# A change to a kernel

A Trainium2 kernel in Tile for eight cores. Each change is traced through the code before it is run; then its result is given, and at the end why.

## The inputs

From the reference program:

~~~python
kernel_name = 'mk_decoder_preln_d1_seqx_r8_586054'
~~~

The reference program's inputs, by name, type and shape, before any split over the cores:

~~~text
x: bfloat16 [1, 1024, 128]
ctx_1024: bfloat16 [1, 6404, 128]
L0_attn_W_dq: bfloat16 [128, 32]
L0_attn_W_uq: bfloat16 [32, 128]
L0_attn_W_dkv: bfloat16 [128, 32]
L0_attn_W_uk: bfloat16 [32, 128]
L0_attn_W_uv: bfloat16 [32, 128]
L0_attn_W_o: bfloat16 [128, 128]
L0_xattn_Wq: bfloat16 [128, 16, 8]
L0_xattn_Wk: bfloat16 [128, 16, 8]
L0_xattn_Wv: bfloat16 [128, 16, 8]
L0_xattn_Wo: bfloat16 [16, 8, 128]
L0_ffn_w_gate: bfloat16 [384, 128]
L0_ffn_w_up: bfloat16 [384, 128]
L0_ffn_w_down: bfloat16 [128, 384]
~~~

## The kernel

This version passes the check below. Parts that the changes do not touch are left out, as marked.

~~~python
import math
import ml_dtypes
import numpy as np
import concourse.bass as bass
from concourse import mybir
F32 = mybir.dt.float32
BF16 = mybir.dt.bfloat16
ALU = mybir.AluOpType
ACTF = mybir.ActivationFunctionType
AX = mybir.AxisListType
NEG = -1.0e30
MAGIC = 1.5 * 2.0**23
def input_shard_spec():
    return {}
def _const_tables():
    p = np.arange(128)
    ident = np.eye(128, dtype=np.float32)
    cent = np.eye(128, dtype=np.float32) - 1.0 / 128.0
    delta32 = np.zeros((128, 2, 4, 16), np.float32)
    e16 = np.zeros((128, 4, 16), np.float32)
    for r in range(128):
        delta32[r, (r % 32) // 16, :, r % 16] = 1.0
# ... lines 23 to 29 left out
    for r in range(128):
        for g in range(8):
            if r // 32 == g // 2 and r % 32 < 4:
                vsel[r, g] = 1.0
    tab = np.concatenate(
# ... lines 35 to 37 left out
    for c in range(8):
        i32 = (p % 32)[:, None]
        core[c, :, :256] = np.where(np.arange(256)[None, :] > 8 * i32 + c, NEG, 0.0)
        core[c, :, 256:] = np.where(
            (np.arange(128)[None, :] > 8 * i32 + c) & (i32 < 16), NEG, 0.0
        )
    f32 = np.concatenate([ident, bd, bd * (8.0 ** -0.5)], axis=1).astype(np.float32)
    return tab.astype(ml_dtypes.bfloat16), core.astype(ml_dtypes.bfloat16), f32
def kernel(tc, ins, outs):
    nc = tc.nc
    V, A, T, G = nc.vector, nc.scalar, nc.tensor, nc.gpsimd
# ... lines 49 to 57 left out
    PAD = {mybir.EngineType.PE, mybir.EngineType.Activation, mybir.EngineType.DVE}
    groups = [list(range(8))]
    PC = 3 * 128 + 3 * 8 * 17
    def sync_after(inst, target):
        tc.add_manual_dep(
            inst.ins,
            target.ins.name,
            mybir.DependencyInfo(mybir.DependencyClass.Sync, mybir.DependencyReason.DATA),
            reason="pair the row tiles",
        )
    with contextlib.ExitStack() as es:
# ... lines 69 to 75 left out
        def ps2(dtype=F32, n=1024):
            return sp.tile([128, n], dtype, tag="S", name="S")
        def pm(dtype=F32, n=512):
            return mp.tile([128, n], dtype, tag="M", name="M")
        xr = x.rearrange("(j p) d -> p j d", p=128)
        xt = cp.tile([128, 8, 128], BF16, name="xt")
        nc.sync.dma_start(out=xt[:, 0:4, :], in_=xr[:, 0:4, :])
        xm = cp.tile([128, 128], BF16, name="xm")
# ... lines 84 to 87 left out
        tab = cp.tile([128, tab_np.shape[1]], BF16, name="tab")
        nc.scalar.dma_start(out=tab[:, 0:256], in_=tab_d[:, 0:256])
        wd = cp.tile([128, 64], BF16, name="wd")
        nc.scalar.dma_start(out=wd[:, 0:32], in_=ins["L0_attn_W_dq"][:, :])
        nc.scalar.dma_start(out=wd[:, 32:64], in_=ins["L0_attn_W_dkv"][:, :])
        wu = cp.tile([64, 3, 128], BF16, name="wu")
        for k, nm in enumerate(("L0_attn_W_uq", "L0_attn_W_uk", "L0_attn_W_uv")):
            G.dma_start(
                out=wu[:, k, :], in_=ins[nm][:, :].unsqueeze(0).broadcast_to([2, 32, 128])
            )
        ctx_o = cp.tile([128, 8, 128], BF16, name="ctx_o")
# ... lines 99 to 102 left out
        wk = cp.tile([128, 128], BF16, name="wk")
        wv = cp.tile([128, 128], BF16, name="wv")
# ... lines 105 to 108 left out
        cm = cp.tile([128, 384], BF16, name="cm")
# ... lines 110 to 114 left out
        cf = cp.tile([128, f32_np.shape[1]], F32, name="cf")
        nc.sync.dma_start(out=cf[:], in_=f32_d[:])
        wq = cp.tile([128, 128], BF16, name="wq")
        wo_s = cp.tile([128, 128], BF16, name="wo_s")
        wo_x = cp.tile([128, 128], BF16, name="wo_x")
        ctx_l = cp.tile([4, 128], BF16, name="ctx_l")
# ... lines 121 to 124 left out
        wg = cp.tile([128, 3, 128], BF16, name="wg")
        nc.sync.dma_start(out=wg[:], in_=ins["L0_ffn_w_gate"].rearrange("(t p) d -> p t d", p=128))
        wup = cp.tile([128, 3, 128], BF16, name="wup")
        nc.sync.dma_start(out=wup[:], in_=ins["L0_ffn_w_up"].rearrange("(t p) d -> p t d", p=128))
        wdn = cp.tile([128, 384], BF16, name="wdn")
# ... lines 130 to 139 left out
        oall = mp.tile([128, 512], F32, tag="O", name="oall")
        wuq4 = cp.tile([64, 4, 4, 4, 8], BF16, name="wuq4")
        L = cp.tile([128, 4, 128], BF16, name="L")
        aT_s = cp.tile([128, 128], BF16, name="aT_s")
        aT_x = cp.tile([128, 128], BF16, name="aT_x")
        wq4 = cp.tile([128, 4, 4, 4, 8], BF16, name="wq4")
        v_self = cp.tile([128, 8, 8, 32], BF16, name="v_self")
        kv_o = cp.tile([128, 2, PC], BF16, name="kv_o")
        kv_c = cp.tile([128, 2 * 128 + 2 * 8 * 17], BF16, name="kv_c")
        kv_all = [cp.tile([128, 8, PC], BF16, name=f"kv_all{k}") for k in range(2)]
        slots = [cp.tile([1, 8, k], F32, name=f"slot{n}") for n, k in enumerate((1, 2, 1, 1))]
        every = cp.tile([128, 8, 128], BF16, name="every")
        ones1 = cp.tile([1, 128], F32, name="ones1")
        inv1 = cp.tile([1, 128], F32, name="inv1")
        floors = cp.tile([1, 4], F32, name="floors")
        zeros = cp.tile([128, 256], BF16, name="zeros")
        warm = cp.tile([128, 1], F32, name="warm")
        pars = [cp.tile([128, k], F32, name=f"par{n}") for n, k in enumerate((1, 2, 1, 1))]
        v_l = cp.tile([128, 8, 32], BF16, name="v_l")
        k_l = cp.tile([128, 32], BF16, name="k_l")
        cl = cp.tile([128, 4, 32], BF16, name="cl")
        qx = cp.tile([128, 2, 256], BF16, name="qx")
        qa = cp.tile([128, 512], BF16, name="qa")
        kmx = cp.tile([128, 6], BF16, name="kmx")
        kmb = cp.tile([128, 4], BF16, name="kmb")
        bnd = cp.tile([128, 2], F32, name="bnd")
        q_st = cp.tile([128, 256], BF16, name="q_st")
        m_st = cp.tile([128, 256], BF16, name="m_st")
        kv_st = cp.tile([128, 2, 384], BF16, name="kv_st")
        k_sts = cp.tile([128, 6, 128], BF16, name="k_sts")
        v_sts = cp.tile([128, 6, 136], BF16, name="v_sts")
        k_st = cp.tile([128, 128], BF16, name="k_st")
        v_st = cp.tile([128, 136], BF16, name="v_st")
        mxp = cp.tile([128, 4, 18], F32, name="mxp")
        mxx = cp.tile([128, 4], F32, name="mxx")
        unsafe = cp.tile([1, 1], mybir.dt.int32, name="unsafe")
# ... lines 176 to 206 left out
        def busy(o_, n, start=False, early=False):
            for _ in range(n):
                T.matmul(
                    out=o_[:, 0:256],
                    lhsT=zeros[:, 0:128],
                    rhs=zeros[:] if early else kh[:, 0:256],
                    start=start,
                    stop=start,
                    skip_group_check=True,
                )
        lnb = cp.tile([128, 2], F32, name="lnb")
        V.memset(lnb[:, 0:1], 1e-5)
        V.memset(lnb[:, 1:2], math.log(8.0**-0.5))
        def ln_stats(tiles, name, scaled=False, between=None):
            n = len(tiles)
            st = wp.tile([128, n, 6], F32, name=name + "_st")
            mv = wp.tile([128, n, 2], F32, name=name + "_mv")
            for k, t_ in enumerate(tiles):
                if k == 4 and between:
                    between()
                V.bn_stats(out=st[:, k, :], in_=t_)
            for k in range(n):
                V.bn_aggr(out=mv[:, k, :], in_=st[:, k, :])
            return mv, ln_rstd(mv, n, name, scaled)
        def ln_rstd(mv, n, name, scaled):
            r = wp.tile([128, n], F32, name=name + "_r")
            l = wp.tile([128, n], F32, name=name + "_l")
            A.activation(out=l[:], in_=mv[:, :, 1], func=ACTF.Ln, bias=lnb[:, 0:1])
            m = n - 1 if scaled else n
            A.activation(out=r[:, 0:m], in_=l[:, 0:m], func=ACTF.Exp, scale=-0.5)
            if scaled:
                A.activation(out=r[:, m:n], in_=l[:, m:n], func=ACTF.Exp, scale=-0.5, bias=lnb[:, 1:2])
            return r
        xT = wp.tile([128, 9, 128], BF16, name="xT")
        cs = wp.tile([128, 9, 32], F32, name="cs")
        cb = wp.tile([128, 9, 64], BF16, name="cb")
        cT = wp.tile([64, 9, 128], BF16, name="cT")
        kh = wp.tile([128, 1024], BF16, name="kh")
        kl = wp.tile([128, 1024], BF16, name="kl")
        qh = wp.tile([128, 512], BF16, name="qh")
        ql = wp.tile([128, 512], BF16, name="ql")
        wc = wp.tile([128, 2, 64], BF16, name="wc")
        SL = ((0, 5), (5, 9))
        SRC = (
# ... lines 251 to 253 left out
        rst = {}
        def q_stats(half, between=None):
            rst[half] = ln_stats(SRC[half], f"ln1{half}", half == 0, between)[1]
        def q_xT(half):
# ... lines 258 to 269 left out
        def q_c(half):
            s0, s1 = SL[half]
            pc = ps2() if half == 0 else oall
            for k in range(s1 - s0):
                wsl = slice(0, 32) if s0 + k == 4 else slice(32, 64)
                o_ = pc[:, 32 * k : 32 * k + 32]
                T.matmul(out=o_, lhsT=xT[:, s0 + k, :], rhs=wc[:, 0, wsl], start=True, stop=False)
                T.matmul(out=o_, lhsT=xT[:, s0 + k, :], rhs=wc[:, 1, wsl], start=False, stop=True)
            return pc
        def q_cs(half, pc):
            s0, s1 = SL[half]
            n = s1 - s0
            if half == 1:
                ev = wp.tile([128, 128], F32, name="cev")
# ... lines 284 to 297 left out
        def q_cT(half):
            s0, s1 = SL[half]
            n = s1 - s0
            pt = ps2(BF16, 2048) if half == 0 else pm(BF16, 1024)
            for k in range(n):
                T.transpose(out=pt[0:64, 128 * k : 128 * k + 128], in_=cb[:, s0 + k, :], identity=ident)
            (A.copy if half == 0 else V.tensor_copy)(out=cT[:, s0:s1, :].rearrange("p j t -> p (j t)"), in_=pt[0:64, 0 : 128 * n])
        def q_kq(half, pk=None):
            t0 = 0 if half == 0 else 5
            pk = pk or ps2()
            pq = pm() if half == 0 else pk[:, 512:1024]
            for r in range(4):
                T.matmul(
# ... lines 311 to 324 left out
        def q_kq_copy(half, pq, pk):
            ks = slice(512 * half, 512 * half + 512)
            qs = slice(256 * half, 256 * half + 256)
            A.copy(out=kh[:, ks], in_=pk[:, 0:512])
            V.tensor_copy(out=qh[:, qs], in_=pq[:, 0:256])
            V.tensor_tensor(out=ql[:, qs], in0=pq[:, 0:256], in1=qh[:, qs], op=ALU.subtract)
            V.tensor_tensor(out=kl[:, ks], in0=pk[:, 0:512], in1=kh[:, ks], op=ALU.subtract)
        def q_v(half):
            t0 = 0 if half == 0 else 5
            pv = oall if half == 0 else pm()
            for k in range(4):
                T.matmul(
                    out=pv[:, 128 * k : 128 * k + 128], lhsT=cT[:, t0 + k, :], rhs=wu[:, 2, :], start=True, stop=True
                )
            return pv
        def q_vcopy(half, pv, copy=A.copy):
            copy(
                out=v_self[:, 4 * half : 4 * half + 4, :, 0:16],
                in_=pv[:, 0:512].rearrange("p (j g k) -> p j g k", j=4, g=8),
            )
        mx = wp.tile([128, 2, 4, 4], F32, name="mx")
        mrow = wp.tile([128, 512], BF16, name="mrow")
        deferred = []
        def max_gen(a, u, hps=(0, 1), split=False):
            nk = 256 * (a + 1)
            k0 = 512 * u
            kn = min(512, nk - k0)
            band = k0 + kn == nk
            pss = {hp: ps2() for hp in hps if not (split and hp)}
            single = (oall, pm()) if split else None
            hgs = [hg for hg in range(4) if hg // 2 in hps]
            qc = slice(128 * a, 128 * a + 128)
            def view(t):
                return t[:].rearrange("p (b k) -> p b k", b=2)[:, :, 0:kn]
            def reduce(hp, src=None):
                if split and hp:
                    for k in range(2):
                        V.tensor_reduce(
                            out=mx[:, u, a, 2 + k : 3 + k], in_=single[k][:, 0:kn], axis=AX.X, op=ALU.max
                        )
                    return None
                return V.tensor_reduce(
                    out=mx[:, u, a, 2 * hp : 2 * hp + 2], in_=view(src or pss[hp]), axis=AX.X, op=ALU.max
                )
            def evacuate(hp):
                t = wp.tile([128, 1024], F32, name=f"mxs{a}{u}{hp}")
                A.copy(out=view(t), in_=view(pss[hp]))
                deferred.append(lambda: reduce(hp, t))
            for step in range(4 if band else 3):
                for hg in hgs:
                    rows = slice(32 * hg, 32 * hg + 32)
                    c0 = 0 if split and hg > 1 else 512 * (hg % 2)
                    ps = single[hg - 2] if split and hg > 1 else pss[hg // 2]
                    if step < 3:
                        T.matmul(
# ... lines 380 to 382 left out
                            start=step == 0,
                            stop=step == 2 and not band,
                        )
                    else:
                        T.matmul(
                            out=ps[:, c0 + kn - 256 : c0 + kn],
# ... lines 389 to 395 left out
        def max_mm(a, u, hps=(0, 1), split=False):
            for r in max_gen(a, u, hps, split):
                pass
            return r[0]
        def max_row(half):
            hs = slice(2 * half, 2 * half + 2)
            if half == 1:
                V.tensor_tensor(out=mx[:, 0, hs, :], in0=mx[:, 0, hs, :], in1=mx[:, 1, hs, :], op=ALU.max)
            V.tensor_scalar(
                out=L[:].rearrange("p a (h k) -> p a h k", k=32)[:, hs, :, 0],
                in0=mx[:, 0, hs, :],
                scalar1=-1.0,
                scalar2=None,
                op0=ALU.mult,
            )
            yield
            pmr = pm()
            for k in range(2):
                a = 2 * half + k
                T.matmul(out=pmr[:, 128 * k : 128 * k + 128], lhsT=L[:, a, :], rhs=ident, start=True, stop=True)
            V.tensor_copy(out=mrow[:, 256 * half : 256 * half + 256], in_=pmr[:, 0:256])
        def sa_geom(half, jp):
            js = (2 * jp, 2 * jp + 1)
            c0 = [max(64 * j, 256 * half) for j in js]
            w = [256 * (half + 1) - c for c in c0]
            return js, c0, w, (0, w[0])
        def sa_s(half, jp, steps, pss):
            js, c0, w, off = sa_geom(half, jp)
            for step in steps:
                for n, j in enumerate(js):
                    diag = 64 * j >= 256 * half
                    kc = slice(128 * j, 128 * j + 128)
                    qc = slice(c0[n], c0[n] + w[n])
                    if step == 4 and not diag:
                        continue
                    for hg in range(4):
                        rows = slice(32 * hg, 32 * hg + 32)
                        b0 = 512 * (hg % 2) + off[n]
                        ps = pss[hg // 2]
                        if step < 4:
                            T.matmul(
                                out=ps[:, b0 : b0 + w[n]],
                                lhsT=(kh[rows, kc], kl[rows, kc], kh[rows, kc], ones_row[rows, :])[step],
                                rhs=(qh, qh, ql, mrow)[step][rows, qc],
                                start=step == 0 and n == 0,
                                stop=step == 3,
                                skip_group_check=True,
                            )
                        else:
                            T.matmul(
                                out=ps[:, b0 : b0 + 64],
                                lhsT=negt[rows, :],
                                rhs=e16[rows, :],
# ... lines 449 to 453 left out
        def sa_e(half, jp, pss):
            _, _, w, _ = sa_geom(half, jp)
            pts, acts = [], []
            for hp in range(2):
                pt_ = pp.tile([128, 2, 512], BF16, tag="P", name="P")
# ... lines 459 to 467 left out
        UNITS = ((0,), (1,), (2,), (3,), (4,), (5,), (6, 7))
        def unit_geom(n):
            js = UNITS[n]
            c0 = [max(64 * j, 256) for j in js]
            w = [512 - c for c in c0]
            return js, c0, w, [sum(w[:k]) for k in range(len(js))]
        def unit_s(n):
            js, c0, w, off = unit_geom(n)
            ps = ps2()
            for hp in range(2):
                if hp == 1:
                    T.drain()
                for k, j in enumerate(js):
                    kc = slice(128 * j, 128 * j + 128)
                    qc = slice(c0[k], c0[k] + w[k])
                    diag = j >= 4
                    for step in range(5 if diag else 4):
                        for b in range(2):
                            hg = 2 * hp + b
                            rows = slice(32 * hg, 32 * hg + 32)
                            b0 = 512 * b + 256 * hp + off[k]
                            if step < 4:
                                T.matmul(
                                    out=ps[:, b0 : b0 + w[k]],
                                    lhsT=(kh[rows, kc], kl[rows, kc], kh[rows, kc], ones_row[rows, :])[step],
                                    rhs=(qh, qh, ql, mrow)[step][rows, qc],
                                    start=step == 0 and k == 0 and hp == 0,
                                    stop=step == 3 and not diag,
                                    skip_group_check=True,
                                )
                            else:
                                T.matmul(
                                    out=ps[:, b0 : b0 + 64],
                                    lhsT=negt[rows, :],
                                    rhs=e16[rows, :],
                                    start=False,
                                    stop=True,
                                    skip_group_check=True,
                                )
            return [ps]
        def unit_e(n, pss):
            _, _, w, _ = unit_geom(n)
            pt_ = pp.tile([128, 2, 512], BF16, tag="P", name="P")
            act = A.activation(
                out=pt_[:].rearrange("p b (h k) -> p b h k", h=2)[:, :, :, 0 : sum(w)],
                in_=pss[0][:].rearrange("p (b h k) -> p b h k", b=2, h=2)[:, :, :, 0 : sum(w)],
                func=ACTF.Exp,
            )
            return [pt_], [act]
        def unit_pv(n, pt_):
            js, c0, w, off = unit_geom(n)
            for k, j in enumerate(js):
                for g in range(8):
                    hp, ct = g // 4, g % 4
# ... lines 522 to 534 left out
        def sa_pv(half, jp, pts, hp, start):
            js, c0, w, off = sa_geom(half, jp)
            for n, j in enumerate(js):
                for ct in range(4):
                    g = 4 * hp + ct
                    b, e = ct // 2, ct % 2
                    o0 = 128 * hp + (c0[n] - 256 * half) // 2
                    T.matmul(
# ... lines 543 to 546 left out
                        ],
                        start=(start and n == 0 and hp == 0),
                        stop=False,
                        skip_group_check=True,
                    )
        def attn_t(o_ap, aT, half, name, blocked, copy=None):
            copy = copy or V.tensor_copy
            osb = wp.tile([128, 256], BF16, name=name + "_osb")
            if blocked:
                for h in range(2):
# ... lines 557 to 559 left out
                    )
            else:
                copy(out=osb[:], in_=o_ap)
            yield
# ... lines 564 to 567 left out
            rden = wp.tile([64, 2, 2, 4], F32, name=name + "_rden")
            V.reciprocal(out=rden[:], in_=tv[:, :, :, :, 16])
            av = wp.tile([64, 2, 4, 2, 8], BF16, name=name + "_av")
# ... lines 571 to 582 left out
        def attn_out(aT, wo, resid, name):
            if name == "xa":
                with tc.If(flag[0] > 0):
                    cross_guarded()
            po = pm()
            T.matmul(out=po[:, 0:128], lhsT=aT[:], rhs=wo, start=True, stop=True)
            xo = wp.tile([128, 128], F32, name=name + "_x")
            V.tensor_tensor(out=xo[:], in0=po[:, 0:128], in1=resid, op=ALU.add)
            return xo
        def cross_q(x1, half):
            st2 = wp.tile([128, 6], F32, name=f"ln2{half}_st")
            mv2 = wp.tile([128, 1, 2], F32, name=f"ln2{half}_mv")
# ... lines 595 to 598 left out
            xn2 = wp.tile([128, 128], BF16, name=f"xn2{half}")
# ... lines 600 to 605 left out
            xn2T = wp.tile([128, 64], BF16, name=f"xn2T{half}")
# ... lines 607 to 617 left out
            if half == 0:
                A.activation(out=qx[:, half, :], in_=pq[:, 0:256], func=ACTF.Copy, scale=8.0**-0.5)
            else:
                V.tensor_scalar(
                    out=qx[:, half, :], in0=pq[:, 0:256], scalar1=8.0**-0.5, scalar2=None, op0=ALU.mult
                )
        x1s = []
        def sa_finish(half):
            yield from attn_t(oall[:, 0:256], aT_s, half, f"sa{half}", True, A.copy if half == 0 else None)
            x1s.append(attn_out(aT_s, wo_s[:], xm[:], f"sa{half}"))
            yield from cross_q(x1s[-1], half)
        ctx_t = tp2.tile([128, 1024], BF16, tag="ctxT", name="ctxT")
        def prep_t():
            t1 = pm(BF16, 1024)
            for k in range(8):
                T.transpose(out=t1[:, 128 * k : 128 * k + 128], in_=ctx_o[:, k, :], identity=ident)
            for k in range(2):
                A.copy(out=ctx_t[:, 512 * k : 512 * k + 512], in_=t1[:, 512 * k : 512 * k + 512])
        def prep_k(u, copy=A.copy):
            t2 = pm()
            T.matmul(
                out=t2[:, 0:384], lhsT=wk[:], rhs=ctx_t[:, 384 * u : 384 * u + 384], start=True, stop=True
            )
            copy(out=kv_o[:, u, 0:384], in_=t2[:, 0:384])
        def prep_v(u, copy=A.copy):
            t3 = pm()
            for k in range(3):
                c = 3 * u + k
                T.matmul(
                    out=t3[:, 128 * k : 128 * k + 128],
                    lhsT=ctx_t[:, 128 * c : 128 * c + 128],
                    rhs=wv[:],
                    start=True,
                    stop=True,
                )
            copy(
                out=kv_ov[:, u, :, :, 0:16],
                in_=t3[:, 0:384].rearrange("p (c g k) -> p c g k", c=3, g=8),
            )
        def prep_send(u):
            inc = cc.remote_dma_broadcast_einops(
                kv_all[u][:], kv_o[:, u, :], remote_sem=cc.sems[u], repeat="R p f -> S p R f"
            )
            cc.wait_inc(cc.sems[u], inc, acquire=[kv_all[u][:]])
        def prep_c():
            t4 = oall
            T.matmul(out=t4[:, 0:256], lhsT=wk[:], rhs=ctx_t[:, 768:1024], start=True, stop=True)
            for k in range(2):
                T.matmul(
                    out=t4[:, 256 + 128 * k : 384 + 128 * k],
                    lhsT=ctx_t[:, 768 + 128 * k : 896 + 128 * k],
                    rhs=wv[:],
                    start=True,
                    stop=True,
                )
        def prep_c_copy():
            t4 = oall
            V.tensor_copy(out=kv_c[:, 0:256], in_=t4[:, 0:256])
            V.tensor_copy(
                out=kv_cv[:, :, :, 0:16], in_=t4[:, 256:512].rearrange("p (c g k) -> p c g k", c=2, g=8)
            )
        def prep_last():
            t1 = pm(BF16, 1024)
            T.transpose(out=t1[:, 0:4], in_=ctx_l[:], identity=ident[0:4, 0:4])
            V.tensor_copy(out=cl[:, :, 0:4], in_=t1[:, 0:4].unsqueeze(1).broadcast_to([128, 4, 4]))
            yield
            t2 = pm()
            T.matmul(out=t2[:, 0:32], lhsT=wk[:], rhs=cl[:, 0, :], start=True, stop=True)
            T.matmul(
                out=t2[:, 128:256], lhsT=cl[:].rearrange("p a b -> p (a b)"), rhs=wv[:], start=True, stop=True
            )
            V.tensor_copy(out=k_l[:], in_=t2[:, 0:32])
            V.tensor_tensor(
                out=v_l[:, :, 0:16],
                in0=t2[:, 128:256].rearrange("p (g k) -> p g k", g=8),
                in1=vsel.unsqueeze(2).broadcast_to([128, 8, 16]),
                op=ALU.mult,
            )
            V.tensor_copy(out=v_l[:, :, 16:17], in_=vsel.unsqueeze(2))
        def k_of(c):
            if c < 2:
                return kv_c[:, 128 * c : 128 * c + 128]
            u, i = (c - 2) // 24, (c - 2) % 24
            return kv_all[u][:, i // 3, 128 * (i % 3) : 128 * (i % 3) + 128]
        def v_of(c, g):
            if c < 2:
                return kv_cv[:, c, g, :]
            u, i = (c - 2) // 24, (c - 2) % 24
            o = 384 + 136 * (i % 3) + 17 * g
            return kv_all[u][:, i // 3, o : o + 17]
        def cross_s(half, st, after, tile_major=False):
            pss = [ps2(), ps2()]
            order = [(n, hg) for n in range(2) for hg in range(4)]
            if tile_major:
                order.sort(key=lambda o: o[1] // 2)
            for n, hg in order:
                kc = k_of(2 * st + n)
                if True:
                    rows = slice(32 * hg, 32 * hg + 32)
                    b0 = 512 * (hg % 2) + 256 * n
                    mm = T.matmul(
                        out=pss[hg // 2][:, b0 : b0 + 256],
                        lhsT=kc[rows, :],
                        rhs=qx[rows, half, :],
                        start=True,
                        stop=True,
                    )
                    if after is not None:
                        sync_after(mm, after)
                        after = None
            return pss
        def cross_e(pss):
            pts, acts = [], []
            for hp in range(2):
                pt_ = pp.tile([128, 2, 512], BF16, tag="P", name="P")
                acts.append(
                    A.activation(out=pt_[:].rearrange("p a b -> p (a b)"), in_=pss[hp][:], func=ACTF.Exp)
                )
                pts.append(pt_)
            return pts, acts
        def cross_pv(base, st, pts, hp, start):
            for n in range(2):
                for ct in range(4):
                    g = 4 * hp + ct
                    b, e = ct // 2, ct % 2
                    T.matmul(
                        out=oall[32 * ct : 32 * ct + 17, base + 128 * hp : base + 128 * hp + 128],
                        lhsT=v_of(2 * st + n, g),
                        rhs=pts[hp][:, b, 256 * n + 128 * e : 256 * n + 128 * e + 128],
                        start=(start and hp == 0 and n == 0),
                        stop=False,
                        skip_group_check=True,
                    )
        def cross_last(half, base):
            ps = ps2()
            for hg in range(4):
                rows = slice(32 * hg, 32 * hg + 32)
                T.matmul(out=ps[rows, 0:256], lhsT=k_l[rows, :], rhs=qx[rows, half, :], start=True, stop=True)
            yield from last_pv(ps, base)
        def last_pv(ps, base):
            yield
            pt_ = pp.tile([128, 2, 512], BF16, tag="P", name="P")
            A.activation(out=pt_[:, 0, 0:256], in_=ps[:, 0:256], func=ACTF.Exp)
            yield
            for g in range(8):
                ct, e = g % 4, g % 2
                T.matmul(
                    out=oall[32 * ct : 32 * ct + 32, base + 128 * (g // 4) : base + 128 * (g // 4) + 128],
                    lhsT=v_l[:, g, :],
                    rhs=pt_[:, 0, 128 * e : 128 * e + 128],
                    start=False,
                    stop=True,
                    skip_group_check=True,
                )
        LIMIT = 60.0
        flag = []
        def bound_k(n):
            if n < 4:
                src = kv_all[n // 2][:, 4 * (n % 2) : 4 * (n % 2) + 4, 0:384]
                V.tensor_reduce(out=kmx[:, n : n + 1], in_=src, axis=AX.XY, op=ALU.max, apply_absolute_value=True)
            else:
                for m, src in ((4, kv_c[:, 0:256]), (5, k_l[:])):
                    V.tensor_reduce(
                        out=kmx[:, m : m + 1], in_=src, axis=AX.X, op=ALU.max, apply_absolute_value=True
                    )
        def bound_q():
            for hg in range(4):
                rows = slice(32 * hg, 32 * hg + 32)
                V.tensor_reduce(out=kmb[rows, hg : hg + 1], in_=kmx[rows, :], axis=AX.X, op=ALU.max)
            qf = qx[:].rearrange("p h q -> p (h q)")
            V.scalar_tensor_tensor(out=qa[:], in0=qf, scalar=-1.0, in1=qf, op0=ALU.mult, op1=ALU.max)
            yield
            pb = pm()
            for a in range(4):
                T.matmul(
                    out=pb[:, 4 * a : 4 * a + 4], lhsT=qa[:, 128 * a : 128 * a + 128], rhs=kmb[:], start=True, stop=True
                )
            V.tensor_reduce(out=bnd[:, 0:1], in_=pb[:, 0:16], axis=AX.X, op=ALU.max)
            G.partition_all_reduce(bnd[:, 1:2], bnd[:, 0:1], 128, bass.bass_isa.ReduceOp.absmax)
            V.tensor_scalar(out=unsafe[:], in0=bnd[0:1, 1:2], scalar1=LIMIT, scalar2=None, op0=ALU.is_gt)
        def bound_load():
            flag.append(nc.values_load(unsafe[:], min_val=0, max_val=1))
        def cross_guarded():
            qf = qx[:].rearrange("p h q -> p (h q)")
            with tc.For_i(0, 4) as a:
                V.tensor_copy(out=q_st[:, 0:128], in_=qf[:, bass.ds(a * 128, 128)])
                def piece(k_rows, w, n):
                    for hp in range(2):
# ... lines 806 to 820 left out
                        )
                piece(lambda rows: kv_c[rows, 0:256], 256, slice(0, 1))
                piece(lambda rows: k_l[rows, 0:4], 4, slice(1, 2))
                with tc.For_i(0, 8) as r:
                    for u in range(2):
                        V.tensor_copy(out=kv_st[:, u, :], in_=kv_all[u][:, bass.ds(r, 1), 0:384])
                        piece(lambda rows: kv_st[rows, u, 0:384], 384, bass.ds(r + (2 + 8 * u), 1))
                V.tensor_reduce(out=mxx[:], in_=mxp[:], axis=AX.X, op=ALU.max)
                V.tensor_scalar(
                    out=L[:, 0, :].rearrange("p (h k) -> p h k", k=32)[:, :, 0],
                    in0=mxx[:],
                    scalar1=-1.0,
                    scalar2=None,
                    op0=ALU.mult,
                )
# ... lines 836 to 838 left out
            with tc.For_i(0, 2) as half:
                V.tensor_copy(out=q_st[:], in_=qf[:, bass.ds(half * 256, 256)])
                V.tensor_copy(out=m_st[:], in_=mrow[:, bass.ds(half * 256, 256)])
                def chunk():
                    pss = [ps2(), ps2()]
                    for hg in range(4):
                        rows = slice(32 * hg, 32 * hg + 32)
                        o_ = pss[hg // 2][:, 512 * (hg % 2) : 512 * (hg % 2) + 256]
                        T.matmul(out=o_, lhsT=k_st[rows, :], rhs=q_st[rows, :], start=True, stop=False)
                        T.matmul(out=o_, lhsT=ones_row[rows, :], rhs=m_st[rows, :], start=False, stop=True)
                    for hp in range(2):
                        pt_ = pp.tile([128, 2, 512], BF16, tag="P", name="P")
                        A.activation(
                            out=pt_[:, :, 0:256],
                            in_=pss[hp][:].rearrange("p (b k) -> p b k", b=2)[:, :, 0:256],
                            func=ACTF.Exp,
                        )
                        for ct in range(4):
                            T.matmul(
                                out=oall[32 * ct : 32 * ct + 17, 128 * hp : 128 * hp + 128],
                                lhsT=v_st[:, 17 * (4 * hp + ct) : 17 * (4 * hp + ct) + 17],
                                rhs=pt_[:, ct // 2, 128 * (ct % 2) : 128 * (ct % 2) + 128],
                                start=False,
                                stop=False,
                                skip_group_check=True,
                            )
                for ct in range(4):
                    T.matmul(
                        out=oall[32 * ct : 32 * ct + 32, 0:256],
                        lhsT=zeros[:, 0:32],
                        rhs=kh[:, 0:256],
                        start=True,
                        stop=False,
                        skip_group_check=True,
                    )
                with tc.For_i(0, 2) as c:
                    V.tensor_copy(out=k_st[:], in_=kv_c[:, 0:256].rearrange("p (c k) -> p c k", c=2)[:, bass.ds(c, 1), :])
                    V.tensor_copy(out=v_st[:], in_=kv_c[:, 256:].rearrange("p (c k) -> p c k", c=2)[:, bass.ds(c, 1), :])
                    chunk()
                with tc.For_i(0, 8) as r:
                    for u in range(2):
                        src = kv_all[u][:, bass.ds(r, 1), :]
                        V.tensor_copy(out=k_sts[:, 3 * u : 3 * u + 3, :], in_=src[:, :, 0:384])
                        V.tensor_copy(out=v_sts[:, 3 * u : 3 * u + 3, :], in_=src[:, :, 384:])
                    with tc.For_i(0, 6) as k:
                        V.tensor_copy(out=k_st[:], in_=k_sts[:, bass.ds(k, 1), :])
                        V.tensor_copy(out=v_st[:], in_=v_sts[:, bass.ds(k, 1), :])
                        chunk()
                ps = ps2()
                for hg in range(4):
                    rows = slice(32 * hg, 32 * hg + 32)
                    T.matmul(out=ps[rows, 0:256], lhsT=k_l[rows, :], rhs=q_st[rows, :], start=True, stop=False)
                    T.matmul(
                        out=ps[rows, 0:256], lhsT=ones_row[rows, 0:32], rhs=m_st[rows, :], start=False, stop=True
                    )
                for _ in last_pv(ps, 0):
                    pass
                for _ in attn_t(oall[:, 0:256], aT_x, half, "xg", False):
                    pass
        BASE = (256, 0)
        def pipeline(steps, bg, pss, loose):
            def s_of(step, after):
                if step[0] == "x":
                    return cross_s(step[1], step[2], None if i in loose else after, i in loose)
                return unit_s(step[1])
            def e_of(step, pss):
                return cross_e(pss) if step[0] == "x" else unit_e(step[1], pss)
            def pv_of(step, pts, hp, first):
                if step[0] == "x":
                    cross_pv(BASE[step[1]], step[2], pts, hp, first)
                elif hp == 0:
                    unit_pv(step[1], pts[0])
            exps = []
            i = 0
            seen = set()
            prev = None
            for i, step in enumerate(steps):
                pts, acts = e_of(step, pss)
                exps += acts
                if i + 1 < len(steps):
                    kinds = [k[0] for k in steps[max(i - 1, 0) : i + 2]]
                    after_unit = len(kinds) == 3 and kinds[0] == "s"
                    if kinds[-1] == "s":
                        n = 3 if after_unit else 1
                    else:
                        n = 1 if kinds[-2] == "s" else 8 if after_unit else 7 if i == 0 else 2 if i < 5 else 5
                    if True:
                        base = BASE[step[1]] if step[0] == "x" else 0
                        busy(oall[:, base : base + 256], n)
                    pss = s_of(steps[i + 1], exps[-2])
                if prev is not None:
                    pv_of(prev[0], prev[1], 1, False)
                first = step[0] == "x" and step[1] not in seen
                if first:
                    seen.add(step[1])
                pv_of(step, pts, 0, first)
                prev = (step, pts)
                for fn in bg.get(i, ()):
                    fn()
            pv_of(prev[0], prev[1], 1, False)
        qx0 = q_xT(0)
        next(qx0)
        pw = pm()
        T.matmul(out=pw[:, 0:64], lhsT=cent, rhs=wd[:], start=True, stop=True)
        next(qx0)
        def w_split():
            V.tensor_copy(out=wc[:, 0, :], in_=pw[:, 0:64])
            V.tensor_tensor(out=wc[:, 1, :], in0=pw[:, 0:64], in1=wc[:, 0, :], op=ALU.subtract)
        q_stats(0, w_split)
        pc = q_c(0)
        prep_t()
        busy(oall, 4, True, True)
        for _ in q_cs(0, pc):
            pass
        q_cT(0)
        prep_c()
        pk = ps2()
        busy(pk[:, 512:1024], 2, True, True)
        for r in range(4):
            V.tensor_copy(
                out=wuq4[:, r, :, r, :], in_=wu[:, 0, :].rearrange("p (g r d) -> p g r d", g=4, r=4)[:, :, r, :]
            )
        q_stats(1)
        prep_c_copy()
        pq, pk = q_kq(0, pk)
        q_kq_copy(0, pq, pk)
        next(q_xT(1))
        red = max_mm(0, 0, split=True)
        red(0)
        red(1)
        red = max_mm(1, 0)
        prep_k(0)
        qcs = q_cs(1, q_c(1))
        next(qcs)
        tl = [ps2()]
        busy(tl[0], 2, True)
        prep_v(0)
        pv = q_v(0)
        q_vcopy(0, pv)
        prep_send(0)
        for r in range(4):
            G.tensor_copy(
                out=wq4[:, r, :, r, :], in_=wq[:].rearrange("p (g r d) -> p g r d", g=4, r=4)[:, :, r, :]
            )
        red(0)
# ... lines 984 to 989 left out
        next(qcs)
        next(mrow0, None)
        sa_s(0, 0, (1, 2, 4, 3), ss0)
        next(qcs, None)
        p0, _ = sa_e(0, 0, ss0)
        q_cT(1)
# ... lines 996 to 1002 left out
        V.tensor_copy(out=qh[:, 256:512], in_=pq[:, 0:256])
        V.tensor_copy(out=kh[:, 512:1024], in_=pk[:, 0:512])
        V.tensor_tensor(out=ql[:, 256:512], in0=pq[:, 0:256], in1=qh[:, 256:512], op=ALU.subtract)
# ... lines 1006 to 1010 left out
        V.tensor_tensor(out=kl[:, 512:1024], in0=pk[:, 0:512], in1=kh[:, 512:1024], op=ALU.subtract)
# ... lines 1012 to 1023 left out
        next(fin)
        e20(1)
        m21 = max_gen(2, 1)
        for _ in range(4):
            m21t = next(m21)[1]
        busy(m21t, 2)
        r21, e21 = next(m21)
        next(fin)
        busy(m21t, 2)
        next(fin, None)
        busy(m21t, 2)
        r21(0)
        pss0 = cross_s(0, 0, None)
        r21(1)
        last = prep_last()
        def dequant(w_ap, name):
            w4 = w_ap.rearrange("p (b k) -> p b k", k=32)
            s = wp.tile([128, 12], F32, name=name + "_s")
            V.tensor_reduce(out=s[:], in_=w4, axis=AX.X, op=ALU.max, apply_absolute_value=True)
            V.tensor_scalar(out=s[:], in0=s[:], scalar1=1.0 / 7.0, scalar2=1e-12, op0=ALU.mult, op1=ALU.max)
            si = wp.tile([128, 12], F32, name=name + "_si")
            V.reciprocal(out=si[:], in_=s[:])
            wn = wp.tile([128, 12, 32], F32, name=name + "_wn")
            V.tensor_tensor(out=wn[:], in0=w4, in1=si[:].unsqueeze(2).broadcast_to([128, 12, 32]), op=ALU.mult)
            V.tensor_scalar(out=wn[:], in0=wn[:], scalar1=MAGIC, scalar2=MAGIC, op0=ALU.add, op1=ALU.subtract)
            V.tensor_scalar(out=wn[:], in0=wn[:], scalar1=-8.0, scalar2=7.0, op0=ALU.max, op1=ALU.min)
            wb = wp.tile([128, 384], BF16, name=name + "_wb")
            V.tensor_tensor(
                out=wb[:].rearrange("p (b k) -> p b k", k=32),
                in0=wn[:],
                in1=s[:].unsqueeze(2).broadcast_to([128, 12, 32]),
                op=ALU.mult,
            )
            yield
            wT = cp.tile([128, 384], BF16, name=name + "_wT")
            wts[name] = wT
            tp = pm(BF16, 1024)
            for t in range(3):
                T.transpose(out=tp[:, 128 * t : 128 * t + 128], in_=wb[:, 128 * t : 128 * t + 128], identity=ident)
            V.tensor_copy(out=wT[:], in_=tp[:, 0:384])
        def max_tail(u, hp):
            max_mm(3, u, (hp,))(hp)
        wts = {}
        steps = [("x", 0, k) for k in range(8)]
        xs = iter(range(8, 25))
        for n, gap in enumerate((2, 2, 2, 1, 1, 1, 0)):
            steps.append(("s", n))
            steps += [("x", 0, next(xs)) for _ in range(gap)]
        steps += [("x", 0, k) for k in xs]
        sa_end = steps.index(("s", 6))
        b0 = len(steps)
        steps += [("x", 1, k) for k in range(25)]
        fin1 = sa_finish(1)
        bg = {k: [] for k in range(len(steps))}
        def at(k, gen):
            bg[k].append(lambda: next(gen, None))
        mrow1 = max_row(1)
        cl0, cl1 = cross_last(0, 256), cross_last(1, 0)
        bq = bound_q()
        bg[0] += [lambda: max_tail(0, 0)]
        bg[1] += [lambda: max_tail(0, 1)]
        bg[2] += [lambda: max_tail(1, 0)]
        bg[3] += [lambda: max_tail(1, 1)]
        bg[4] += deferred
        bg[12] += [lambda: q_vcopy(1, q_v(1), V.tensor_copy)]
        at(5, mrow1)
        at(6, mrow1)
        bg[4] += [lambda: prep_k(1, V.tensor_copy)]
        bg[9] += [lambda: prep_v(1, V.tensor_copy), lambda: prep_send(1)]
        at(8, last)
        at(10, last)
        for k in range(3):
            at(b0 - 5 + k, cl0)
            at(b0 + 7 + k, cl1)
        loose = {1, 2, 3, 4, b0 - 4, b0 + 8}
        bg[12] += [lambda: bound_k(0), lambda: bound_k(1)]
        bg[14] += [lambda: bound_k(2), lambda: bound_k(3), lambda: bound_k(4)]
        for k in range(sa_end + 1, b0):
            at(k, fin1)
        xa0 = attn_t(oall[:, 256:512], aT_x, 0, "xa0", False)
        for k in range(b0 + 1, b0 + 5):
            at(k, xa0)
        at(b0 + 10, bq)
        at(b0 + 12, bq)
        bg[b0 + 16] += [bound_load]
        for n, (w_ap, name) in enumerate(
            ((wg[:].rearrange("p t d -> p (t d)"), "wg"), (wup[:].rearrange("p t d -> p (t d)"), "wu"), (wdn[:], "wd"))
        ):
            d = dequant(w_ap, name)
            at(b0 + 12 + 3 * n, d)
            at(b0 + 14 + 3 * n, d)
        pipeline(steps, bg, pss0, loose)
        pad.close()
        x1 = x1s[-1]
        wgT, wuT, wdT = wts["wg"], wts["wu"], wts["wd"]
        for _ in attn_t(oall[:, 0:256], aT_x, 1, "xa1", False):
            pass
        x2 = attn_out(aT_x, wo_x[:], x1[:], "xa")
        mv3, r3 = ln_stats([x2[:]], "ln3")
        xn3 = wp.tile([128, 128], F32, name="xn3")
        V.tensor_scalar(
            out=xn3[:], in0=x2[:], scalar1=mv3[:, 0, 0:1], scalar2=r3[:], op0=ALU.subtract, op1=ALU.mult
        )
        def global_scale(n, stats, k, floor=None):
            G.partition_all_reduce(pars[n][:], stats[:], 128, bass.bass_isa.ReduceOp.absmax)
            inc = cc.remote_dma_broadcast_einops(
                slots[n][:], pars[n][0:1, :], remote_sem=cc.sems[2 + n], repeat="R p f -> S p R f"
            )
            cc.wait_inc(cc.sems[2 + n], inc, acquire=[slots[n][:]])
            bp = pm()
            T.matmul(
                out=bp[:, 8 * k : 9 * k],
                lhsT=ones1[:],
                rhs=floor[0:1, :] if floor else floors[:, n : n + 1].broadcast_to([1, k]),
                start=True,
                stop=True,
            )
            T.matmul(
                out=bp[:, 0 : 8 * k],
                lhsT=inv1[:],
                rhs=slots[n][:].rearrange("p r k -> p (r k)"),
                start=True,
                stop=True,
            )
            sc = wp.tile([128, k], F32, name=f"sc{n}")
            V.tensor_reduce(
                out=sc[:], in_=bp[:, 0 : 9 * k].rearrange("p (r k) -> p k r", k=k), axis=AX.X, op=ALU.max
            )
            si = wp.tile([128, k], F32, name=f"si{n}")
            V.reciprocal(out=si[:], in_=sc[:])
            return sc, si
        def absmax(out_ap, in_ap):
            V.tensor_reduce(out=out_ap, in_=in_ap, axis=AX.X, op=ALU.max, apply_absolute_value=True)
        def quant(out_ap, in_ap, sc):
            V.tensor_scalar(out=out_ap, in0=in_ap, scalar1=sc, scalar2=MAGIC, op0=ALU.mult, op1=ALU.add)
            V.tensor_scalar(
                out=out_ap, in0=out_ap, scalar1=MAGIC + 32767.0, scalar2=MAGIC - 32768.0, op0=ALU.min, op1=ALU.max
            )
        def scaled(out_ap, in_ap, sc):
            V.tensor_scalar(out=out_ap, in0=in_ap, scalar1=MAGIC, scalar2=sc, op0=ALU.subtract, op1=ALU.mult)
        def ft(name, n=384, k=F32):
            return wp.tile([128, n], k, name=name)
        pad.enter_context(tc.manual_schedule(engines={mybir.EngineType.DVE}))
        st0, st1, st2, st3 = (ft(f"st{n}", k) for n, k in enumerate((1, 2, 1, 1)))
        absmax(st0[:], xn3[:])
        tA = ps2()
# ... lines 1170 to 1175 left out
        pgs = [ps2(), ps2()]
        for u, w in enumerate((wgT, wuT)):
            for t in range(3):
                T.matmul(
# ... lines 1180 to 1195 left out
        V.tensor_scalar(out=sg[:], in0=sg[:], scalar1=MAGIC, scalar2=MAGIC + 65535.0, op0=ALU.max, op1=ALU.min)
        V.scalar_tensor_tensor(out=hh[:], in0=sg[:], scalar=MAGIC, in1=gq[:], op0=ALU.subtract, op1=ALU.mult)
# ... lines 1198 to 1207 left out
        V.scalar_tensor_tensor(out=oo[:], in0=tq[:], scalar=MAGIC, in1=uq[:], op0=ALU.subtract, op1=ALU.mult)
        absmax(st3[:], oo[:])
        s2t, f3, s3 = (ft(n, 1) for n in ("s2t", "f3", "s3"))
        V.tensor_scalar(out=s2t[:], in0=s2[:], scalar1=1.0 / 65536.0, scalar2=None, op0=ALU.mult)
        V.tensor_scalar(out=f3[0:1, :], in0=i2[0:1, :], scalar1=65536.0e-12, scalar2=None, op0=ALU.mult)
        u3, q3 = global_scale(3, st3, 1, f3)
        oq = ft("oq", 384, BF16)
        V.tensor_scalar(out=tq[:], in0=oo[:], scalar1=q3[:, 0:1], scalar2=MAGIC, op0=ALU.mult, op1=ALU.add)
        V.tensor_scalar(
            out=tq[:], in0=tq[:], scalar1=MAGIC + 32767.0, scalar2=MAGIC - 32768.0, op0=ALU.min, op1=ALU.max
        )
        V.tensor_scalar(out=oq[:], in0=tq[:], scalar1=MAGIC, scalar2=None, op0=ALU.subtract)
        V.tensor_tensor(out=s3[:], in0=u3[:], in1=s2t[:], op=ALU.mult)
        pd = ps2()
# ... lines 1222 to 1238 left out
~~~

## The check

Each version is built for the chip and then run in the instruction-level simulator with its race detector on. The run must end, and the outputs must be finite and agree with the reference within bounds. A version can fail by a data race, a semaphore race, a deadlock, NaN or inf, wrong values, a read of memory that it has not written, or a refusal by the build. The simulator fills memory that was never written with NaN and refuses most reads of bytes that still belong to an earlier tile. Tile gives a tile its slot at its first write; tiles of one tag take their slots in the order in which the code first writes them, while other ready work may be reordered; a deadlock over slots is found when the kernel is built.

## Change 1, to the kernel above

~~~diff
--- before.py
+++ after.py
@@ -705,12 +705,14 @@
             u, i = (c - 2) // 24, (c - 2) % 24
             o = 384 + 136 * (i % 3) + 17 * g
             return kv_all[u][:, i // 3, o : o + 17]
-        def cross_s(half, st, after, tile_major=False):
+        def cross_s(half, st, after, tile_major=False, mid=None):
             pss = [ps2(), ps2()]
             order = [(n, hg) for n in range(2) for hg in range(4)]
             if tile_major:
                 order.sort(key=lambda o: o[1] // 2)
-            for n, hg in order:
+            for k, (n, hg) in enumerate(order):
+                if k == 4 and mid:
+                    mid()
                 kc = k_of(2 * st + n)
                 if True:
                     rows = slice(32 * hg, 32 * hg + 32)
@@ -899,7 +901,7 @@
         def pipeline(steps, bg, pss, loose):
             def s_of(step, after):
                 if step[0] == "x":
-                    return cross_s(step[1], step[2], None if i in loose else after, i in loose)
+                    return cross_s(step[1], step[2], None if i in loose else after, i in loose, mids.get(i))
                 return unit_s(step[1])
             def e_of(step, pss):
                 return cross_e(pss) if step[0] == "x" else unit_e(step[1], pss)
@@ -921,7 +923,7 @@
                     if kinds[-1] == "s":
                         n = 3 if after_unit else 1
                     else:
-                        n = 1 if kinds[-2] == "s" else 8 if after_unit else 7 if i == 0 else 2 if i < 5 else 5
+                        n = 1 if kinds[-2] == "s" else 8 if after_unit else 7 if i == 0 else 2 if i < 6 else 5
                     if True:
                         base = BASE[step[1]] if step[0] == "x" else 0
                         busy(oall[:, base : base + 256], n)
@@ -1080,14 +1082,12 @@
         mrow1 = max_row(1)
         cl0, cl1 = cross_last(0, 256), cross_last(1, 0)
         bq = bound_q()
-        bg[0] += [lambda: max_tail(0, 0)]
-        bg[1] += [lambda: max_tail(0, 1)]
-        bg[2] += [lambda: max_tail(1, 0)]
-        bg[3] += [lambda: max_tail(1, 1)]
-        bg[4] += deferred
-        bg[12] += [lambda: q_vcopy(1, q_v(1), V.tensor_copy)]
+        mids = {i: lambda k=k: max_tail(k // 2, k % 2) for k, i in enumerate((1, 2, 4, 5))}
+        bg[2] += [deferred[0]]
+        bg[3] += [deferred[1]]
         at(5, mrow1)
         at(6, mrow1)
+        bg[12] += [lambda: q_vcopy(1, q_v(1), V.tensor_copy)]
         bg[4] += [lambda: prep_k(1, V.tensor_copy)]
         bg[9] += [lambda: prep_v(1, V.tensor_copy), lambda: prep_send(1)]
         at(8, last)
@@ -1095,7 +1095,7 @@
         for k in range(3):
             at(b0 - 5 + k, cl0)
             at(b0 + 7 + k, cl1)
-        loose = {1, 2, 3, 4, b0 - 4, b0 + 8}
+        loose = {1, 2, 3, 4, 5, 6, b0 - 4, b0 + 8}
         bg[12] += [lambda: bound_k(0), lambda: bound_k(1)]
         bg[14] += [lambda: bound_k(2), lambda: bound_k(3), lambda: bound_k(4)]
         for k in range(sa_end + 1, b0):
~~~

### Trace

1. The diff, hunk by hunk.
 - `cross_s` gains `mid`. It is called before matmul index 4, between the matmuls into the two S-tag PSUM tiles.
 - `s_of` passes `mids.get(i)`.
 - The `busy` count becomes 2 for `i < 6` (was 5). It writes zeros-weighted matmuls to `oall`.
 - The `max_tail` calls leave bg[0..3] for `mids` at i = 1, 2, 4, 5. `deferred` leaves bg[4] and becomes `deferred[0]` in bg[2] and `deferred[1]` in bg[3]. The `q_vcopy` line for bg[12] moves in the text.
 - `loose` gains 5 and 6.

2. Names and Python binding. `mids` is assigned in the kernel body before `pipeline(steps, bg, pss0, loose)` is called, so the closure finds it. `lambda k=k: max_tail(k // 2, k % 2)` binds k early, giving k=0..3 → (u,hp) = (0,0),(0,1),(1,0),(1,1) at i = 1, 2, 4, 5. `mid()` takes no argument. In `cross_s` the new loop variable `k` collides with nothing, since `kc` comes from `k_of(2 * st + n)`. `s_of` reads pipeline's `i`, which has its current value when it is called.

3. Does `mid` land between the two tiles? i = 1, 2, 4, 5 are all in `loose`, so `tile_major` is true. The stable sort by `o[1] // 2` gives (0,0),(0,1),(1,0),(1,1),(0,2),(0,3),(1,2),(1,3). Indices 0 to 3 fill pss[0] and 4 to 7 fill pss[1]. At k=4 pss[0] is complete and pss[1] is untouched. Steps 2, 3, 5 and 6 are all "x" (the first eight are), so no mid is lost to `unit_s`.

4. Slots of tag S. Each tile is 1024 fp32, or 4 KiB per partition, which is two banks. The pool line is left out. The Trainium skill's PSUM page gives eight banks; tags O and M take at least one bank each, so S has at most three slots, and three is assumed. pss[1] has its `tile()` call before the max tile but is written after it, and slots go by first write, so the order is pss[0], max tile, pss[1].
 - Call the tiles of step n Xn0 and Xn1.
 - i=0: X10 takes the slot freed by `r21(1)`; X11 takes X00's after its exp. X01's slot frees after its exp.
 - i=1: X20 takes X01's slot; the max tile takes X10's after exp; X21 takes X11's after exp.
 - i=2: X30, the second max tile and X31 take the slots of X20, the max tile and X21 as the exps and the DVE reduce free them.
 - i=3: X40 and X41 take the slots of X30 and the second max tile as they are freed, and X31's likely is the one that becomes free.
 - i=4: X50 takes the free slot; the third max tile and X51 take X40's and X41's.
 - i=5: X60 waits for the exp of X50 or the third reduce, whichever frees a slot first; the fourth max tile and X61 take the other slots as they are freed.
 - i=6: X70 and X71 wait for the first two of the fourth reduce and the exps of X60 and X61.
 Every waited-for reduce or exp precedes in code the tile that waits for it.

5. Could the waits form a cycle? The new element is that Xn1 may now wait for the second exp of the current step, where before only the later max tile did. That exp writes a P tile. Could its P slot need a `pv` matmul that PE issues after Xn1? At iteration i, `pv_of(prev, ..., 1, ...)` comes after `s_of`. With two P slots, the second exp of step 1 would need step 0's hp=1 P tile released, which happens behind X21; but X21 can take the max tile's slot once its reduce is done, so this is not a cycle. With three or more, that exp can take the slot of step 0's hp=0 tile, whose `pv` ran in iteration 0. For step 2, the two P tiles then need at most pv(0,hp1) and pv(1,hp0), both issued in iteration 1. The `pp` pool line is left out. A loop that deliberately carries `prev` and its hp=1 half across an iteration suggests more than two buffers, but the printed lines do not settle it.

6. DVE order for those reduces. Ahead of the first `max_tail` reduce stand `r21(1)` and earlier work. The deferred reduce in bg[2] reads an SBUF copy made by `evacuate` before the pipeline. Ahead of the fourth reduce stands bg[4]'s `prep_k(1, V.tensor_copy)`, whose matmul PE issues in iteration 4. None waits on a later S tile.

7. Are all maxima ready for `max_row(1)`? Its first `next` is in bg[5] and reads `mx[:, 0, 2:4, :]` and `mx[:, 1, 2:4, :]`. Row a=3 gets (1,1) in the mid of i=5, and `s_of` runs before the `for fn in bg.get(i, ())` loop of the same iteration, so all four writes precede it. Row a=2, u=1 comes from `r21(0)` and `r21(1)`. Row a=2, u=0 comes from the deferred reduces in bg[2] and bg[3].

8. Does `deferred` hold exactly two entries? A third would be dropped and leave stale or NaN maxima; fewer would raise an IndexError. Only `evacuate` appends. `max_mm` returns `r[0]`, the reduce, so its callers never evacuate. `r21` serves both halves of a=2, u=1. `e20(1)` is printed; the partner for hp=0 would be in left-out lines. At most hp = 0 and 1 exist for a=2, u=0, so two is the natural count, though the first call is unseen.

9. `mrow` for half 1 is written in bg[6]. Its first reader here is `unit_s(0)`, step 8, issued at i=7, so the order holds. The max matmuls read `kh`, `kl`, `qh` and `ql` of half 1, written before the pipeline starts.

10. Row tiles and banks. The Trainium skill's PSUM page says different row tiles must not access one bank at the same time. In `cross_s`, `b0 = 512 * (hg % 2) + 256 * n` in `pss[hg // 2]` gives each hg its own bank; `max_gen`'s `c0` does the same when not split. The max tile is a separate tile. For the `cross_s` and max tiles of the pipeline, reuse of a bank by another row tile passes through an exp or a reduce that has waited for the old matmuls, so the old writes have finished.

11. Dropping `sync_after` at i=5 and 6: was it needed for data? It holds the first matmul until `exps[-2]`, to pair the row tiles. The tile's own release dependency still orders reuse of its slot, and `qx` and `kv_all` dependencies are tracked by Tile. Only timing changes.

12. `busy` at i=5 issues two matmuls where five ran, with `start=False` and zero weights, into `oall[:, 256:512]`. They add zero to an accumulation already begun by pv at i=0, so the value is unaffected. bg[12] still has `q_vcopy` first, then `bound_k(0)` and `bound_k(1)`; M-tag use is unchanged in order there, and `max_tail` uses no M tile because `split` is False.

13. Weighing. No certain fault follows from the printed lines. The riskiest new dependency is X21's wait for a slot, which the second exp of the current step or the max tile's reduce can free. The riskiest access is `max_row(1)` reading `mx`, closed by `s_of` preceding `bg[5]` and by `deferred[0]` and `deferred[1]`. The forecast is a pass, with a small remainder for a slot deadlock through the unseen pool sizes.

Verdict before the run: it passes the check (chance of passing: 85 in 100).

### Result

The version passed the check.

## Why change 1 passed

A near version read memory that it had not written, or went out of bounds:

~~~text
concourse.bass_interp.WorkerFailure: Worker process crashed during simulation: 1 (exit code 1), 2 (exit code 1), 3 (exit code 1), 4 (exit code 1), 5 (exit code 1), 6 (exit code 1), 7 (exit code 1), 8 (exit code 1)
Worker 1 raised RuntimeError: Attempt to read data for sbuf tensor mrow_236 (id: 76) accessed memory that's uninitialized
(The other workers' errors are in this exception's `raised`, and on stderr.)
~~~

From that version to this one:

~~~diff
--- before.py
+++ after.py
@@ -1086,4 +1086,7 @@
         bg[2] += [deferred[0]]
         bg[3] += [deferred[1]]
+        at(5, mrow1)
+        at(6, mrow1)
+        bg[12] += [lambda: q_vcopy(1, q_v(1), V.tensor_copy)]
         bg[4] += [lambda: prep_k(1, V.tensor_copy)]
         bg[9] += [lambda: prep_v(1, V.tensor_copy), lambda: prep_send(1)]
~~~

The scores of the second half of the self-attention need `mrow[:, 256:512]`. It could have broken where `max_tail` moved into `mids` and the surrounding `bg` lines were rewritten. `mrow1 = max_row(1)` only makes a generator. Its body runs only through `at(5, mrow1)` (which scales the maxima into `L`) and `at(6, mrow1)` (which writes `mrow`).

The last `max_tail` runs in `s_of` at i=5, before that iteration's `bg[5]`. `deferred[0]` and `deferred[1]` run in `bg[2]` and `bg[3]`. So every maximum printed here is in place before the row is formed. `unit_s(0)`, step 8, issued at i=7, is the first reader in the pipeline, with `qc` starting at 256.

The near version lacks both `at` lines and the `q_vcopy` line. Its run stops on uninitialized `mrow_236`. The reading instruction is not named; likely it is the step-3 matmul of `unit_s(0)`, whose `rhs` is `mrow[rows, qc]`. The missing `q_vcopy` would likewise leave the second half of `v_self` columns 0:16 without a printed writer, but that was not reported.

The deciding rule, that memory must be written before it is read, comes from the check and the message.

On a chip. No chip run of this version is shown, and a pass in the simulator leaves that open.

The trace in hindsight. The forecast was right. Step 9 decided it, with step 7 for the maxima feeding it: `mrow` is written in bg[6], and the reader is issued at i=7. Step 4 assumed three S slots, step 5 left the unseen `pp` pool size open, and step 8 rested on left-out calls that fill `deferred`. The pass settles that no slot deadlock is found at build and that `deferred[1]` exists. It does not give the pool sizes, and it does not show on its own that `deferred` holds no third entry.

To carry over. When background work in a generator-driven pipeline is rescheduled, check that each generator is still advanced far enough, and before the first step that reads the buffer it writes.
